# A change to a kernel

A Trainium2 kernel in raw Bass. Each change is traced through the code before it is run; then its result is given, and at the end why.

## The inputs

The reference program's inputs, by name, type and shape:

~~~text
r_dense: float32 [2048, 13]
r_s0: int32 [2048]
r_s1: int32 [2048]
r_s2: int32 [2048]
r_s3: int32 [2048]
r_s4: int32 [2048]
r_s5: int32 [2048]
r_s6: int32 [2048]
r_s7: int32 [2048]
L0_rec_E0: float32 [125000, 64]
L0_rec_E1: float32 [25000, 64]
L0_rec_E2: float32 [12500, 64]
L0_rec_E3: float32 [375, 64]
L0_rec_E4: float32 [375, 64]
L0_rec_E5: float32 [1000, 64]
L0_rec_E6: float32 [500, 64]
L0_rec_E7: float32 [100, 64]
L0_rec_w0: float32 [125000, 1]
L0_rec_w1: float32 [25000, 1]
L0_rec_w2: float32 [12500, 1]
L0_rec_w3: float32 [375, 1]
L0_rec_w4: float32 [375, 1]
L0_rec_w5: float32 [1000, 1]
L0_rec_w6: float32 [500, 1]
L0_rec_w7: float32 [100, 1]
L0_rec_wc0: float32 [140625, 1]
L0_rec_wc1: float32 [500000, 1]
L0_rec_Wd_deep: float32 [13, 64]
L0_rec_Wd_wide: float32 [13, 1]
L0_rec_W1: float32 [576, 512]
L0_rec_W2: float32 [512, 256]
L0_rec_W3: float32 [256, 1]
L0_rec_bias: float32 [1, 1]
~~~

## The kernel

This version passes the check below. Parts that the changes do not touch are left out, as marked.

~~~python
import numpy as np
import concourse.bass as bass
from concourse import mybir
from contextlib import ExitStack
P = 128
BATCH = 2048
D = 64
ND = 13
VOCABS = [125000, 25000, 12500, 375, 375, 1000, 500, 100]
H1, H2 = 512, 256
GATHERED = [0, 1, 2]
LOOKED_UP = [3, 4, 6, 7, 5]
FIELDS = GATHERED + LOOKED_UP
NG, NL, NF = len(GATHERED), len(LOOKED_UP), len(FIELDS)
ROW = D + 1
CROSSES = [(3, 4), (5, 6)]
NX = len(CROSSES)
TILES = BATCH // P
BLOCK = 512
BT = BLOCK // P
BLOCKS = BATCH // BLOCK
CHUNKS = [-(-VOCABS[f] // P) for f in LOOKED_UP]
CHUNK0 = [sum(CHUNKS[:i]) for i in range(NL)]
NCH = sum(CHUNKS)
GROUPS = [slice(0, CHUNK0[2]), slice(CHUNK0[2], CHUNK0[4]), slice(CHUNK0[4], NCH)]
CA = CHUNK0[2]
WCOLS = 32
PAIRS = [(0, 1), (2, 5), (3, 4), (6, 7)]
KB = len(PAIRS)
HOME = [next((g, p.index(f)) for g, p in enumerate(PAIRS) if f in p) for f in LOOKED_UP]
W1_ORDER = [2, 3, 1, 0]
M1, M2 = H1 // P, H2 // P
DENSE_AT = [0, 32, 64]
NROWS = DENSE_AT[-1] + ND
IDX_ROWS = NL * TILES
WARM_UP = 5
BUSY = 2
XROWS, XCOLS = VOCABS[CROSSES[0][0]], VOCABS[CROSSES[0][1]]
XPAD = XCOLS + XCOLS % 2
XCHUNKS = -(-XROWS // P)
XTILES = 8
XGROUPS = [range(t, min(t + BT, XTILES)) for t in range(0, XTILES, BT)]
ROUND = 1.5 * 2.0 ** 23
PAUSE, PAUSE_BESIDE_ONEHOTS = 320, 224
ONEHOT_BLOCKS = (1, 2, 3)
CROSSED = {(1, 1): [0], (1, 2): [1], (1, 3): [2], (2, 0): [3], (2, 2): [4], (2, 3): [5],
           (3, 0): [6], (3, 2): [7]}
CROSSED_TOGETHER = BT
def crossed(b, place):
    return CROSSED.get((b, place), [])
IO_ORDER = [("look", 0, i) for i in range(4)] + [("turn", 0, 1), ("look", 0, 4), ("wide", 0, 0)]
IO_ORDER += [("look", 1, 0), ("turn", 0, 0), ("look", 1, 1)]
for _b in range(1, BLOCKS):
    IO_ORDER += [("look", _b, 2), ("look", _b, 3)] + [("crossed", t, 0) for t in crossed(_b, 0)]
    if _b == 1:
        IO_ORDER += [("spread_row", q, 0) for q in range(len(XGROUPS))]
    IO_ORDER += [("look", _b, 4), ("turn", _b, 0)] + [("crossed", t, 0) for t in crossed(_b, 1)]
    IO_ORDER += [("wide", _b, 0), ("sum", _b - 1, 0), ("turn", _b, 1)]
    if _b + 1 < BLOCKS:
        IO_ORDER += [("look", _b + 1, 0)]
    IO_ORDER += [("crossed", t, 0) for t in crossed(_b, 2)]
    if _b + 1 < BLOCKS:
        IO_ORDER += [("look", _b + 1, 1)]
    IO_ORDER += [("crossed", t, 0) for t in crossed(_b, 3)]
IO_ORDER += [("last", BLOCKS - 1, 0)]
IO_AT = {use: k for k, use in enumerate(IO_ORDER)}
IO_BANKS = 3
ACT_OPS = {"look": 2, "wide": 1, "turn": 1, "spread_row": 1, "crossed": 0, "sum": 0, "last": 0}
DVE_OPS = {"look": 0, "wide": 0, "turn": 1, "spread_row": 0, "crossed": 1, "sum": 1, "last": 0}
def halves(use):
    return 2 if use[0] == "turn" and use[2] == 1 else 1
def act_count(k):
    return sum(ACT_OPS[use[0]] * halves(use) for use in IO_ORDER[:k + 1])
def dve_count(k):
    return sum(DVE_OPS[use[0]] * halves(use) for use in IO_ORDER[:k + 1])
def program(nc, index, dense_x_in, dense_s_in, big, small, small_w, wc, wc_rows, wd_rep_t, wd_wide, w1, w2, w3, bias, out):
    f32, bf16, f16, i32 = mybir.dt.float32, mybir.dt.bfloat16, mybir.dt.float16, mybir.dt.int32
    f32r = mybir.dt.float32r
    ALU, ACT, AX = mybir.AluOpType, mybir.ActivationFunctionType, mybir.AxisListType
    idx_dram = nc.dram_tensor("idx_dram", (BLOCKS, NL, BLOCK), f16, kind="Internal").ap()
    with ExitStack() as ctx:
        def sb(name, shape, dt):
            return ctx.enter_context(nc.sbuf_tensor(name, shape, dt))
        def pb(name, shape):
            return ctx.enter_context(nc.psum_tensor(name, shape, f32))
        def sem(name):
            return ctx.enter_context(nc.semaphore(name))
        idx_raw = sb("idx_raw", [P, NF, TILES], i32)
        idx_pair = sb("idx_pair", [P, NX, TILES], f32)
        idx_wrap = sb("idx_wrap", [P, NF + NX, TILES], f32)
        idx_sum = sb("idx_sum", [P, NF + NX, TILES], f32)
        vocab = sb("vocab", [P, NF + NX, TILES], f32)
        vocab_last = sb("vocab_last", [P, NF + NX, TILES], f32)
        idx_gather = sb("idx_gather", [P, NG, TILES], i32)
        idx_cross = sb("idx_cross", [P, NX, TILES], i32)
        idx_look = sb("idx_look", [P, BLOCKS, NL, BT], f16)
# ... lines 97 to 100 left out
        ident = sb("ident", [P, P], f32)
# ... lines 102 to 104 left out
        table_hl = sb("table_hl", [P, NCH, 2 * D], f32r)
# ... lines 106 to 108 left out
        onehot = sb("onehot", [P, NCH, BLOCK], f32r)
        cross_table = table[:].rearrange("p c d -> p (c d)")[:, 0:XCHUNKS * XPAD].rearrange("p (c k) -> p c k", k=XPAD)
        cross_hl = sb("cross_hl", [P, 2, XCHUNKS, XPAD], f32r)
# ... lines 112 to 115 left out
        row_onehot = sb("row_onehot", [P, XCHUNKS, CROSSED_TOGETHER * P], f32r)
# ... lines 117 to 120 left out
        dense_hl = sb("dense_hl", [NROWS, BLOCK], f32r)
# ... lines 122 to 124 left out
        wdense_hl = sb("wdense_hl", [NROWS, H1], f32r)
        w1d_sb = sb("w1d_sb", [D, H1], f32)
        w1_sb = sb("w1_sb", [P, KB, H1], f32)
        w1_hi = sb("w1_hi", [P, KB, H1], f32r)
        w1_lo = sb("w1_lo", [P, KB, H1], f32r)
# ... lines 130 to 136 left out
        xt_hi = [sb(f"xt_hi{h}", [P, KB, BLOCK], f32r) for h in range(2)]
        xt_lo = [sb(f"xt_lo{h}", [P, KB, BLOCK], f32r) for h in range(2)]
# ... lines 139 to 141 left out
        wide_deep_look = [sb(f"wide_deep_look{h}", [P, BLOCK], f32) for h in range(2)]
# ... lines 143 to 152 left out
        result = sb("result", [P, TILES], f32)
        io_ps = [pb(f"io_ps{k}", [P, BLOCK]) for k in range(IO_BANKS)]
        l1_ps = [pb(f"l1_ps{m}", [P, BLOCK]) for m in range(M1)]
        l2_ps = pb("l2_ps", [P, BLOCK])
        spread_ps = [l1_ps[0], l1_ps[1], l1_ps[2], io_ps[IO_BANKS - 1], l1_ps[3]]
        index_loaded = sem("index_loaded")
        table_loaded = [sem(f"table_loaded{k}") for k in range(len(GROUPS))]
# ... lines 160 to 183 left out
        row_index_ready = sem("row_index_ready")
        row_index_stored = sem("row_index_stored")
        index_spread = [sem(f"index_spread{b}") for b in range(BLOCKS)]
        index_turned, index_copied = sem("index_turned"), sem("index_copied")
        wdense_done, wdense_rounded, wdense_split = sem("wdense_done"), sem("wdense_rounded"), sem("wdense_split")
        table_high, table_low = sem("table_high"), sem("table_low")
        look_w_zeroed, look_w_ready = sem("look_w_zeroed"), sem("look_w_ready")
        dense_rounded, dense_split = sem("dense_rounded"), sem("dense_split")
        w1_high, w1_low = sem("w1_high"), sem("w1_low")
        w2_high, w2_low = sem("w2_high"), sem("w2_low")
        rows_gathered = [[sem(f"rows_gathered{b}_{k}") for k in range(2)] for b in range(BLOCKS)]
        cross_gathered = [sem(f"cross_gathered{c}") for c in range(NX)]
        paused = sem("paused")
        onehot_ready = sem("onehot_ready")
        io_full = sem("io_full")
        io_act = sem("io_act")
        io_dve = sem("io_dve")
        l1_done, l1_high, l1_low = sem("l1_done"), sem("l1_high"), sem("l1_low")
        l2_done, h2_ready = sem("l2_done"), sem("h2_ready")
        h2_used = sem("h2_used")
        last_done = sem("last_done")
        vector_step = sem("vector_step")
        result_ready = sem("result_ready")
        result_stored = sem("result_stored")
        pieces = [slice(0, 2 * P), slice(2 * P, 4 * P)]
        def parts(b, m):
            return range(len(pieces)) if (b, m) == (BLOCKS - 1, M2 - 1) else (None,)
        def samples(part):
            return slice(0, BLOCK) if part is None else pieces[part]
        def tiles_of(part):
            s = samples(part)
            return [slice(at, at + P) for at in range(s.start, s.stop, P)] if part == len(pieces) - 1 else [s]
        def l2_bank(part):
            return l2_ps if part is None else l1_ps[part]
        def io_bank(use):
            return io_ps[IO_AT[use] % IO_BANKS]
        def two_tiles(use, h):
            return io_bank(use)[h * D:(h + 1) * D, 0:BT // 2 * P].rearrange("d (s p) -> d s p", p=P)
        def every_other(x, h):
            return x[0:D, 1, :].rearrange("d (s h p) -> d s h p", h=2, p=P)[:, :, h, :]
        block = ctx.enter_context(nc.Block(no_gpsimd_drain=True))
        @block.sync
        def _(sp):
            sp.dma_start(idx_raw[:], index).then_inc(index_loaded, 16)
            def table_part(k):
                sp.dma_start(table[:, GROUPS[k]], small[:, GROUPS[k]]).then_inc(table_loaded[k], 16)
            def w1_part(g):
                sp.dma_start(w1_sb[:, g, :], w1[D + g * P:D + (g + 1) * P, :]).then_inc(w1_loaded[g], 16)
            table_part(0)
            w1_part(2)
            table_part(1)
            sp.dma_start(wd_rep[:], wd_rep_t).then_inc(wd_loaded, 16)
            sp.dma_start(w1d_sb[:], w1[0:D, :]).then_inc(wd_loaded, 16)
            table_part(2)
            w1_part(3)
            sp.dma_start(look_w[:], small_w).then_inc(look_w_loaded, 16)
            def dense_block(b):
                if b > 0:
                    sp.wait_ge(dense_split, b)
                sp.dma_start(dense_x[:], dense_x_in[:, b * BLOCK:(b + 1) * BLOCK]).then_inc(dense_loaded[b], 16)
            dense_block(0)
            sp.wait_ge(row_index_ready, 1)
            sp.dma_start(idx_dram.rearrange("b f (s p) -> (b f s) p", p=P), row_idx[:]).then_inc(row_index_stored, 16)
            for g in (1, 0):
                w1_part(g)
            def spread_block(b):
                sp.dma_start(idx_bc[:, b % (BLOCKS - 1)].rearrange("p f n -> p (f n)"),
                             idx_dram[b].rearrange("f n -> (f n)").unsqueeze(0).to_broadcast([P, NL * BLOCK]))\
                  .then_inc(index_spread[b], 16)
            sp.wait_ge(row_index_stored, 16)
            spread_block(1)
            sp.dma_start(w3_sb[:], w3).then_inc(w3_loaded, 16)
            sp.dma_start(bias_sb[:], bias.to_broadcast([P, 1])).then_inc(bias_loaded, 16)
            sp.dma_start(dense_s[:], dense_s_in).then_inc(dense_s_loaded, 16)
            sp.dma_start(wd_bc[:], wd_wide.to_broadcast([P, ND])).then_inc(wide_weight_loaded, 16)
            sp.wait_ge(index_spread[1], 16)
            sp.wait_ge(w1_low, 2)
            sp.dma_start(w2_sb, w2.rearrange("(k p) n -> p k n", p=P)).then_inc(w2_loaded, 16)
            dense_block(1)
            sp.wait_ge(rows_gathered[0][0], 16 * 2 * BT)
            sp.wait_ge(rows_gathered[0][1], 16 * BT)
            sp.wait_ge(table_low, len(GROUPS))
            sp.dma_start(cross_table, wc_rows).then_inc(cross_table_loaded, 16)
            sp.wait_ge(onehot_ready, NCH)
            for b in range(2, BLOCKS):
                spread_block(b)
            for b in range(2, BLOCKS):
                dense_block(b)
            sp.wait_ge(result_ready, 2)
            sp.dma_start(out, result[:]).then_inc(result_stored, 16)
            sp.wait_ge(result_stored, 16)
        @block.gpsimd
        def _(pool):
            nc.gpsimd.memset(zero[:], 0.0).then_inc(zero_ready, 1)
            nc.gpsimd.iota(row_id[:], pattern=[[P, max(CHUNKS)]], base=0, channel_multiplier=1,
                           allow_small_or_imprecise_dtypes=True).then_inc(row_id_ready, 1)
            nc.gpsimd.iota(col_id[:], pattern=[[1, XPAD]], base=0, channel_multiplier=0,
                           allow_small_or_imprecise_dtypes=True).then_inc(col_id_ready, 1)
            pool.wait_ge(zero_ready, 1)
            for m in (ident16, ident):
                nc.gpsimd.affine_select(out=m[:], in_=zero[:], compare_op=ALU.not_equal, fill=1.0, base=0,
                                        pattern=[[-1, P]], channel_multiplier=1).then_inc(ident_ready, 1)
            pool.wait_ge(ident_ready, 2)
            nc.gpsimd.memset(look_w_parts[:], 0.0).then_inc(look_w_zeroed, 1)
            nc.gpsimd.memset(ones[:], 1.0).then_inc(ones_ready, 1)
            def pause(n, columns):
                if n:
                    pool.wait_ge(paused, n)
                nc.gpsimd.memset(pause_sb[:, 0:columns], 0.0).then_inc(paused, 1)
            pool.wait_ge(gather_index_ready, 1)
            pauses = 0
            for b in range(BLOCKS):
                for fields in ([(2,), (0, 1)] if b == 0 else [(0, 1), (2,)]):
                    for t in range(b * BT, (b + 1) * BT):
                        for f in fields:
                            nc.gpsimd.indirect_dma_start(
                                out=x_two[:, t // 2, t % 2 * ROW:(t % 2 + 1) * ROW] if f == 2 else x_pair[:, t, f * ROW:(f + 1) * ROW],
                                out_offset=None, in_=big[f + t % 2 if f == 2 else f],
                                in_offset=bass.IndirectOffsetOnAxis(ap=idx_gather[:, f, t:t + 1], axis=0),
                            ).then_inc(rows_gathered[b][f // 2], 16)
                            if b > 0:
                                pause(pauses, PAUSE_BESIDE_ONEHOTS if b in ONEHOT_BLOCKS else PAUSE)
                                pauses += 1
            pool.wait_ge(cross_index_ready, 1)
            for c in range(NX):
                for t in range(XTILES if c == 0 else 0, TILES):
                    nc.gpsimd.indirect_dma_start(
                        out=cross[:, c, t:t + 1], out_offset=None, in_=wc[c],
                        in_offset=bass.IndirectOffsetOnAxis(ap=idx_cross[:, c, t:t + 1], axis=0),
                    ).then_inc(cross_gathered[c], 16)
                    if (c, t) != (NX - 1, TILES - 1):
                        pause(pauses, PAUSE)
                        pauses += 1
        @block.scalar
        def _(act):
            def copy_spread(i):
                act.wait_ge(index_turned, i + 1)
                nc.scalar.copy(idx_bc[:, 0, i, :], spread_ps[i][:]).then_inc(index_copied, 1)
            def dense_high(b):
                act.wait_ge(dense_loaded[b], 16)
                if b > 0:
                    act.wait_ge(l1_done, b * M1)
                nc.scalar.copy(dense_hl[:], dense_x[:]).then_inc(dense_rounded, 1)
            def copy_row(q):
                act.wait_ge(io_full, IO_AT["spread_row", q, 0] + 1)
                n = len(XGROUPS[q]) * P
                nc.scalar.copy(row_bc[:, q * BLOCK:q * BLOCK + n], io_bank(("spread_row", q, 0))[:, 0:n]).then_inc(io_act, 1)
            def looked(b, i):
                g, half = HOME[i]
                bank, to = io_bank(("look", b, i)), slice(half * D, (half + 1) * D)
                act.wait_ge(io_full, IO_AT["look", b, i] + 1)
                nc.scalar.copy(xt_hi[b % 2][to, g, :], bank[0:D, :]).then_inc(io_act, 1)
                nc.scalar.copy(xt_lo[b % 2][to, g, :], bank[D:2 * D, :]).then_inc(io_act, 1)
            def wide_looked(b):
                act.wait_ge(io_full, IO_AT["wide", b, 0] + 1)
                if b >= 2:
                    act.wait_ge(io_full, IO_AT["sum", b - 2, 0] + 1)
                nc.scalar.copy(wide_deep_look[b % 2][:], io_bank(("wide", b, 0))[:]).then_inc(io_act, 1)
            def turned_hi(b, g):
                use = ("turn", b, g)
                act.wait_ge(io_full, IO_AT[use] + 1)
                if g == 0:
                    nc.scalar.copy(xt_hi[b % 2][:, 0, :], io_bank(use)[:]).then_inc(io_act, 1)
                else:
                    for h in range(2):
                        nc.scalar.copy(every_other(xt_hi[b % 2], h), two_tiles(use, h)).then_inc(io_act, 1)
            def relu1(b, m):
                act.wait_ge(l1_done, b * M1 + m + 1)
                nc.scalar.activation(h1_hi[:, m, :], l1_ps[m][:], ACT.Relu).then_inc(l1_high, 1)
            def relu2(b, m):
                if b > 0:
                    act.wait_ge(h2_used, (b - 1) * M2 + m + 1)
                for part in parts(b, m):
                    act.wait_ge(l2_done, b * M2 + m + 1 + (part or 0))
                    for s in tiles_of(part):
                        nc.scalar.activation(h2[:, m, s], l2_bank(part)[:, s], ACT.Relu).then_inc(h2_ready, 1)
            def table_high_part(k):
                act.wait_ge(table_loaded[k], 16)
                nc.scalar.copy(table_hl[:, GROUPS[k], 0:D], table[:, GROUPS[k]]).then_inc(table_high, 1)
            def weight_high(g):
                act.wait_ge(w1_loaded[g], 16)
                nc.scalar.copy(w1_hi[:, g, :], w1_sb[:, g, :]).then_inc(w1_high, 1)
            act.wait_ge(warm_up_ready, 1)
            nc.scalar.copy(first_copy[:], zero16[:, 0:1])
# ... lines 368 to 384 left out
            act.wait_ge(wdense_done, 1)
            nc.scalar.copy(wdense_hl[:], l2_ps[0:NROWS, :]).then_inc(wdense_rounded, 1)
            turned_hi(0, 1)
            looked(0, 4)
# ... lines 389 to 396 left out
            for b in range(BLOCKS):
                for m in range(M1):
                    relu1(b, m)
                if b == 0:
                    act.wait_ge(cross_table_loaded, 16)
                    nc.scalar.copy(cross_hl[:, 0], cross_table).then_inc(cross_high, 1)
                relu2(b, 0)
                if b + 1 < BLOCKS:
# ... lines 405 to 420 left out
        def _(dve):
            steps = [0]
            def step(ins):
                steps[0] += 1
                ins.then_inc(vector_step, 1)
                dve.wait_ge(vector_step, steps[0])
            nc.vector.memset(zero16[:], 0.0).then_inc(warm_up_ready, 1)
            def of_field(x, k):
                if not NG <= k < NF:
                    return x[:, k, :]
                return x[:, NG:NF, :].rearrange("p f t -> p (f t)")\
                    .rearrange("p (b f s) -> p b f s", f=NL, s=BT)[:, :, k - NG, :]
# ... lines 433 to 436 left out
            def index_sum(src, lo, hi):
                step(nc.vector.scalar_tensor_tensor(out=idx_wrap[:, lo:hi], in0=src, scalar=0.0,
                                                    in1=vocab[:, lo:hi], op0=ALU.is_lt, op1=ALU.mult))
                step(nc.vector.tensor_tensor(idx_sum[:, lo:hi], idx_wrap[:, lo:hi], src, ALU.add))
            def index_clip(dst, lo, hi, ready):
                nc.vector.scalar_tensor_tensor(out=dst, in0=idx_sum[:, lo:hi], scalar=0.0,
                                               in1=vocab_last[:, lo:hi], op0=ALU.max,
                                               op1=ALU.min).then_inc(ready, 1)
            def build_onehot(b, i, chunks=None):
                every = range(CHUNKS[i]) if chunks is None else chunks
                if every[0] == 0:
                    if b == 0:
                        dve.wait_ge(index_copied, i + 1)
                    elif i == 0:
                        dve.wait_ge(index_spread[b], 16)
                        dve.wait_ge(io_full, IO_AT["wide", b - 1, 0] + 1)
                for c in every:
                    nc.vector.tensor_scalar(
                        onehot[:, CHUNK0[i] + c, :], idx_bc[:, b % (BLOCKS - 1), i, :], row_id[:, c:c + 1],
                        None, ALU.is_equal).then_inc(onehot_ready, 1)
            def weight_low(dst, src, hi, ready, count, done):
                dve.wait_ge(ready, count)
                nc.vector.tensor_tensor(dst, src, hi.bitcast(f32), ALU.subtract).then_inc(done, 1)
            def table_low_part(k):
                dve.wait_ge(table_high, k + 1)
                nc.vector.tensor_tensor(table_hl[:, GROUPS[k], D:], table[:, GROUPS[k]],
                                        table_hl[:, GROUPS[k], 0:D].bitcast(f32), ALU.subtract).then_inc(table_low, 1)
            def w1_low_part(q):
                g = W1_ORDER[q]
                weight_low(w1_lo[:, g, :], w1_sb[:, g, :], w1_hi[:, g, :], w1_high, q + 1, w1_low)
            def turned_lo(b, g):
                use = ("turn", b, g)
                if g == 0:
                    dve.wait_ge(io_act, act_count(IO_AT[use]))
                    nc.vector.tensor_tensor(xt_lo[b % 2][:, 0, :], io_bank(use)[:], xt_hi[b % 2][:, 0, :].bitcast(f32),
                                            ALU.subtract).then_inc(io_dve, 1)
                else:
                    for h in range(2):
                        dve.wait_ge(io_act, act_count(IO_AT[use]) - 1 + h)
                        nc.vector.tensor_tensor(every_other(xt_lo[b % 2], h), two_tiles(use, h),
                                                every_other(xt_hi[b % 2], h).bitcast(f32),
                                                ALU.subtract).then_inc(io_dve, 1)
            def dense_low(b):
                dve.wait_ge(dense_rounded, b + 1)
                low = slice(DENSE_AT[1], DENSE_AT[1] + ND)
                nc.vector.tensor_tensor(dense_hl[low, :], dense_x[low, :],
                                        dense_hl[low, :].bitcast(f32), ALU.subtract).then_inc(dense_split, 1)
            def wdense_low():
                dve.wait_ge(wdense_rounded, 1)
                low = slice(DENSE_AT[2], DENSE_AT[2] + ND)
                nc.vector.tensor_tensor(wdense_hl[low, :], l2_ps[low, :], wdense_hl[low, :].bitcast(f32),
                                        ALU.subtract).then_inc(wdense_split, 1)
            def dense_sum():
                dve.wait_ge(dense_s_loaded, 16)
                dve.wait_ge(wide_weight_loaded, 16)
                step(nc.vector.tensor_tensor(dense_prod, dense_s[:], wd_bc[:].unsqueeze(1).to_broadcast([P, TILES, ND]),
                                             ALU.mult))
                step(nc.vector.tensor_reduce(wide_dense[:], dense_prod, AX.X, ALU.add))
            def relu_lo(b, m):
                dve.wait_ge(l1_high, b * M1 + m + 1)
                nc.vector.scalar_tensor_tensor(out=h1_lo[:, m, :], in0=l1_ps[m][:], scalar=0.0,
                                               in1=h1_hi[:, m, :].bitcast(f32), op0=ALU.max,
                                               op1=ALU.subtract).then_inc(l1_low, 1)
            def weigh_first(b):
                if b == 0:
                    dve.wait_ge(w3_loaded, 16)
                dve.wait_ge(io_act, act_count(IO_AT["wide", b, 0]))
                dve.wait_ge(h2_ready, b * M2 + 1)
                nc.vector.scalar_tensor_tensor(out=wide_deep_look[b % 2][:], in0=h2[:, 0, :], scalar=w3_sb[:, 0:1],
                                               in1=wide_deep_look[b % 2][:], op0=ALU.mult, op1=ALU.add)\
                    .then_inc(h2_used, 1)
            def weigh_second(b):
                dve.wait_ge(h2_used, b * M2 + 1)
                for part in (None, ) if b + 1 < BLOCKS else (0,):
                    dve.wait_ge(h2_ready, b * M2 + 2 + (part or 0))
                    s = samples(part)
                    nc.vector.scalar_tensor_tensor(out=wide_deep_look[b % 2][:, s], in0=h2[:, 1, s], scalar=w3_sb[:, 1:2],
                                                   in1=wide_deep_look[b % 2][:, s], op0=ALU.mult, op1=ALU.add)\
                        .then_inc(h2_used, 1)
# ... lines 516 to 532 left out
            def build_row_onehot(q):
                dve.wait_ge(io_act, act_count(IO_AT["spread_row", q, 0]))
                if q > 0:
                    dve.wait_ge(io_full, IO_AT["crossed", XGROUPS[q][0] - 1, 0] + 1)
                n = len(XGROUPS[q]) * P
                for c in range(XCHUNKS):
                    nc.vector.tensor_scalar(row_onehot[:, c, 0:n], row_bc[:, q * BLOCK:q * BLOCK + n],
                                            row_id[:, c:c + 1], None, ALU.is_equal).then_inc(row_onehot_ready, 1)
            def take_crossed(t):
                use = ("crossed", t, 0)
                dve.wait_ge(io_full, IO_AT[use] + 1)
                if t == 0:
                    dve.wait_ge(col_id_ready, 1)
                else:
                    dve.wait_ge(io_dve, dve_count(IO_AT["crossed", t - 1, 0]))
                nc.vector.scalar_tensor_tensor(out=taken[:], in0=col_id[:], scalar=cross_col[:, t:t + 1],
                                               in1=io_bank(use)[:, 0:XPAD], op0=ALU.is_equal, op1=ALU.mult,
                                               accum_out=cross[:, 0, t:t + 1]).then_inc(io_dve, 1)
            def take_tiles(b, place):
                for t in crossed(b, place):
                    take_crossed(t)
                    if t % BT == BT - 1 and t + 1 < XTILES:
                        build_row_onehot((t + 1) // BT)
            def sum_deep(b):
                use = ("sum", b, 0)
                dve.wait_ge(io_full, IO_AT[use] + 1)
                nc.vector.tensor_reduce(deep[:, b * BT:(b + 1) * BT], io_bank(use)[:].rearrange("p (s k) -> p s k", k=P),
                                        AX.X, ALU.add).then_inc(io_dve, 1)
            def add_rows():
                for b in range(BLOCKS):
                    dve.wait_ge(rows_gathered[b][0], 16 * 2 * BT)
                    dve.wait_ge(rows_gathered[b][1], 16 * BT)
                step(nc.vector.tensor_reduce(wide[:], x_pair[:, :, 0:2 * ROW:2 * ROW - 1], AX.X, ALU.add))
                step(nc.vector.tensor_tensor(wide_rows[:].rearrange("p (s h) -> p s h", h=2),
                                             wide[:].rearrange("p (s h) -> p s h", h=2),
                                             x_two[:, :, 0:2 * ROW:2 * ROW - 1], ALU.add))
                step(nc.vector.tensor_tensor(wide_rows[:], wide_rows[:], wide_dense[:], ALU.add))
            def add_wide():
                dve.wait_ge(bias_loaded, 16)
                dve.wait_ge(cross_gathered[0], 16 * (TILES - XTILES))
                dve.wait_ge(io_dve, dve_count(IO_AT["crossed", XTILES - 1, 0]))
                step(nc.vector.scalar_tensor_tensor(out=wide_bias[:], in0=cross[:, 0, :], scalar=bias_sb[:, 0:1],
                                                    in1=wide_rows[:], op0=ALU.add, op1=ALU.add))
# ... lines 576 to 650 left out
            step(nc.vector.tensor_tensor(wide_cross[:], wide_bias[:], cross[:, 1, :], ALU.add))
            nc.vector.tensor_tensor(result[:, 0:TILES - BT], wide_cross[:, 0:TILES - BT], deep[:], ALU.add)\
                .then_inc(result_ready, 1)
            dve.wait_ge(last_done, 1)
            nc.vector.tensor_tensor(result[:, TILES - BT:], wide_cross[:, TILES - BT:],
                                    io_bank(("last", BLOCKS - 1, 0))[:, 0:BT], ALU.add).then_inc(result_ready, 1)
        @block.tensor
        def _(pe):
            def io_free(use):
                k = IO_AT[use]
                if k >= IO_BANKS:
                    pe.wait_ge(io_act, act_count(k - IO_BANKS))
                    if dve_count(k - IO_BANKS):
                        pe.wait_ge(io_dve, dve_count(k - IO_BANKS))
            def spread_index(i):
                for s in range(BT):
                    last = nc.tensor.matmul(spread_ps[i][:, s * P:(s + 1) * P],
                                            idx_look[:, 0, i, s:s + 1].to_broadcast([P, P]), ident16[:],
                                            start=True, stop=True)
                last.then_inc(index_turned, 1)
            def look_up(b, i):
                use = ("look", b, i)
                io_free(use)
                if (b, i) == (0, IO_BANKS - 1):
                    pe.wait_ge(index_copied, IO_BANKS + 1)
                if b == 0 and i in (0, 2, 4):
                    pe.wait_ge(table_low, 1 + i // 2)
                for c in range(CHUNK0[i], CHUNK0[i] + CHUNKS[i]):
                    pe.wait_ge(onehot_ready, b * NCH + c + 1)
                    last = nc.tensor.matmul(io_bank(use)[:], table_hl[:, c, :], onehot[:, c, :],
                                            start=c == CHUNK0[i], stop=c == CHUNK0[i] + CHUNKS[i] - 1)
                last.then_inc(io_full, 1)
            def look_up_wide(b):
                use, groups = ("wide", b, 0), P // WCOLS
                io_free(use)
                if b == 0:
                    pe.wait_ge(look_w_ready, 1)
                for c in range(NCH):
                    at = c % groups * WCOLS
                    last = nc.tensor.matmul(io_bank(use)[at:at + WCOLS, :], look_w_parts[:, c, :],
                                            onehot[:, c, :].bitcast(bf16)[:, 1::2],
                                            start=c < groups, stop=c >= NCH - groups)
                last.then_inc(io_full, 1)
            def turn(b, g):
                use = ("turn", b, g)
                pe.wait_ge(rows_gathered[b][g], 16 * BT * (2 - g))
                io_free(use)
                for s in range(BT if g == 0 else BT // 2):
                    rows = x_pair[:, b * BT + s] if g == 0 else x_two[:, b * BT // 2 + s]
                    last = nc.tensor.transpose(io_bank(use)[:, s * P:(s + 1) * P], rows[:, 1:1 + 2 * D], ident[:])
                last.then_inc(io_full, 1)
            def spread_row(q):
                use = ("spread_row", q, 0)
                if q == 0:
                    pe.wait_ge(cross_row_ready, 1)
                io_free(use)
                for k, t in enumerate(XGROUPS[q]):
                    last = nc.tensor.matmul(io_bank(use)[:, k * P:(k + 1) * P],
                                            cross_row[:, t:t + 1].to_broadcast([P, P]), ident16[:],
                                            start=True, stop=True)
                last.then_inc(io_full, 1)
            def look_up_crossed(t):
                use = ("crossed", t, 0)
                io_free(use)
                if t == 0:
                    pe.wait_ge(cross_low, 1)
                if t % BT == 0:
                    pe.wait_ge(row_onehot_ready, XCHUNKS * (t // BT + 1))
                for c in range(XCHUNKS):
                    for part in range(2):
                        last = nc.tensor.matmul(io_bank(use)[:, 0:XPAD], row_onehot[:, c, t % BT * P:(t % BT + 1) * P],
                                                cross_hl[:, part, c, :], start=c + part == 0,
                                                stop=c + part == XCHUNKS)
                last.then_inc(io_full, 1)
            def product(dst, w_hi, w_lo, a_hi, a_lo, start, stop):
                nc.tensor.matmul(dst, w_hi, a_hi, start=start, stop=False)
                nc.tensor.matmul(dst, w_hi, a_lo, start=False, stop=False)
                return nc.tensor.matmul(dst, w_lo, a_hi, start=False, stop=stop)
            def layer1_high_first(g, banks):
                k = IO_AT[("look", 0, 1) if g == 2 else ("turn", 0, g)]
                pe.wait_ge(io_act, act_count(k) - (1 if g == 2 else 0))
                pe.wait_ge(w1_high, W1_ORDER.index(g) + 1)
                for m in banks:
                    nc.tensor.matmul(l1_ps[m][:], w1_hi[:, g, m * P:(m + 1) * P], xt_hi[0][:, g, :], start=g == 2, stop=False)
                pe.wait_ge(w1_low, W1_ORDER.index(g) + 1)
                for m in banks:
                    nc.tensor.matmul(l1_ps[m][:], w1_lo[:, g, m * P:(m + 1) * P], xt_hi[0][:, g, :], start=False, stop=False)
                if g == 2:
                    pe.wait_ge(io_act, act_count(k))
                else:
                    pe.wait_ge(io_dve, dve_count(k))
                for m in banks:
                    last = nc.tensor.matmul(l1_ps[m][:], w1_hi[:, g, m * P:(m + 1) * P], xt_lo[0][:, g, :],
                                            start=False, stop=g == 0)
                    if g == 0:
                        last.then_inc(l1_done, 1)
            def layer1(b, g, banks=range(M1)):
                final = 0 if b == 0 else 1
                if g == 2:
                    pe.wait_ge(io_act, act_count(IO_AT["look", b, 1]))
                elif g == 3:
                    pe.wait_ge(io_act, act_count(IO_AT["look", b, 3]))
                else:
                    pe.wait_ge(io_dve, dve_count(IO_AT["turn", b, g]))
                if g == 1:
                    pe.wait_ge(io_act, act_count(IO_AT["look", b, 4]))
                if b == 0:
                    pe.wait_ge(w1_low, W1_ORDER.index(g) + 1)
                for m in banks:
                    c = slice(m * P, (m + 1) * P)
                    if g == 2 and b > 0:
                        pe.wait_ge(l1_low, (b - 1) * M1 + m + 1)
                    if g == 2 and b == 0 and m == M1 - 1:
                        pe.wait_ge(index_copied, NL)
                    last = product(l1_ps[m][:], w1_hi[:, g, c], w1_lo[:, g, c], xt_hi[b % 2][:, g, :],
                                   xt_lo[b % 2][:, g, :], g == 2, g == final)
                    if g == final:
                        last.then_inc(l1_done, 1)
            def dense(b):
                pe.wait_ge(dense_split, b + 1)
                if b == 0:
                    pe.wait_ge(wdense_split, 1)
                for m in range(M1):
                    nc.tensor.matmul(l1_ps[m][:], wdense_hl[:, m * P:(m + 1) * P], dense_hl[:],
                                     start=False, stop=False)
            def layer2(b, m, part=None):
                if part is None:
                    if b == 0 and m == 0:
                        pe.wait_ge(w2_low, 1)
                    if b or m:
                        pe.wait_ge(h2_ready, b * M2 + m)
                else:
                    pe.wait_ge(l1_low, b * M1 + part + 1)
                c, s = slice(m * P, (m + 1) * P), samples(part)
                for k in range(M1):
                    if m == 0:
                        pe.wait_ge(l1_low, b * M1 + k + 1)
                    last = product(l2_bank(part)[:, s], w2_hi[:, k, c], w2_lo[:, k, c], h1_hi[:, k, s],
                                   h1_lo[:, k, s], k == 0, k == M1 - 1)
                last.then_inc(l2_done, 1)
            def turn_deep(b):
                use = ("sum", b, 0)
                pe.wait_ge(h2_used, (b + 1) * M2)
                io_free(use)
                for s in range(BT):
                    last = nc.tensor.transpose(io_bank(use)[:, s * P:(s + 1) * P],
                                               wide_deep_look[b % 2][:, s * P:(s + 1) * P], ident[:])
                last.then_inc(io_full, 1)
            def layer3_sum(b, part, first):
                use = ("last", b, 0)
                pe.wait_ge(h2_used, b * M2 + 1 + (part == 0))
                if first:
                    pe.wait_ge(ones_ready, 1)
                    io_free(use)
                s = samples(part)
                for at in range(s.start, s.stop, P):
                    last = nc.tensor.matmul(io_bank(use)[:, at // P:at // P + 1], wide_deep_look[b % 2][:, at:at + P],
                                            ones[:], start=first and at == s.start, stop=False)
            def layer3_weigh(b, part):
                use = ("last", b, 0)
                for k, s in enumerate(tiles_of(part)):
                    pe.wait_ge(h2_ready, b * M2 + 2 + part + k)
                    at = s.start // P
                    last = nc.tensor.matmul(io_bank(use)[:, at:at + 1], h2[:, 1, s], w3_sb[:, 1:2],
                                            start=False, stop=at == BT - 1)
                last.then_inc(last_done, 1)
            def keep_busy(n, bank):
                for _ in range(n):
                    nc.tensor.matmul(bank[:], zero16[:, 0:P], zero16[:], start=True, stop=True)
            pe.wait_ge(warm_up_ready, 1)
            keep_busy(WARM_UP, io_ps[1])
# ... lines 822 to 824 left out
            spread_index(1)
            nc.tensor.matmul(l2_ps[0:IDX_ROWS, 0:P], idx_look[:].rearrange("p b f s -> p (b f s)"), ident16[:],
                             start=True, stop=True).then_inc(row_index_turned, 1)
            for i in range(2, NL):
                spread_index(i)
# ... lines 830 to 833 left out
            pe.wait_ge(row_index_ready, 1)
            nc.tensor.matmul(l2_ps[0:NROWS, :], wd_rep[:], w1d_sb[:], start=True, stop=True).then_inc(wdense_done, 1)
            look_up(0, 2)
            layer1_high_first(2, range(0, 2))
            look_up(0, 3)
            layer1(0, 2, range(2, M1))
            turn(0, 1)
            look_up(0, 4)
            layer1(0, 3)
            look_up_wide(0)
            layer1(0, 1)
            look_up(1, 0)
            turn(0, 0)
            dense(0)
            look_up(1, 1)
            layer1_high_first(0, range(0, 2))
            layer1(0, 0, range(2, M1))
            for b in range(BLOCKS - 1):
                layer2(b, 0)
                look_up(b + 1, 2)
                look_up(b + 1, 3)
                layer1(b + 1, 2)
                for t in crossed(b + 1, 0):
                    look_up_crossed(t)
                if b == 0:
                    for q in range(len(XGROUPS)):
                        spread_row(q)
                layer2(b, 1)
                look_up(b + 1, 4)
                turn(b + 1, 0)
                layer1(b + 1, 3)
# ... lines 865 to 871 left out
                if b + 2 < BLOCKS:
                    look_up(b + 2, 0)
                for t in crossed(b + 1, 2):
                    look_up_crossed(t)
                if b + 2 < BLOCKS:
                    look_up(b + 2, 1)
                layer1(b + 1, 1)
                for t in crossed(b + 1, 3):
                    look_up_crossed(t)
            layer2(BLOCKS - 1, 0)
            for part in parts(BLOCKS - 1, 1):
                layer2(BLOCKS - 1, 1, part)
            layer3_sum(BLOCKS - 1, 0, True)
            layer3_sum(BLOCKS - 1, 1, False)
            layer3_weigh(BLOCKS - 1, 1)
def kernel(**inputs):
    import concourse.bacc as bacc
    from concourse.bass_utils import run_bass_kernel_spmd
    a = {k: np.ascontiguousarray(v) for k, v in inputs.items()}
    rows = []
    for f, ahead in ((0, True), (1, False), (2, True), (2, False)):
        row = [a[f"L0_rec_w{f}"], a[f"L0_rec_E{f}"]]
        rows.append(np.concatenate(row if ahead else row[::-1], axis=1))
    index = np.stack([a[f"r_s{f}"].reshape(TILES, P) for f in FIELDS])
    index[NG:] = index[NG:].reshape(NL, BLOCKS, BT, P).transpose(1, 0, 2, 3).reshape(NL, TILES, P)
    def padded(name, f):
        return np.pad(a[f"L0_rec_{name}{f}"], ((0, -VOCABS[f] % P), (0, 0)))
    def by_kind(x, axis):
        gap = [(0, 0), (0, 0)]
        gap[axis] = (0, DENSE_AT[1] - ND)
        apart = np.pad(x, gap)
        return np.concatenate([apart] * (len(DENSE_AT) - 1) + [x], axis=axis)
    small = np.concatenate([padded("E", f) for f in LOOKED_UP])
    small_w = np.concatenate([padded("w", f) for f in LOOKED_UP])
# ... lines 906 to 919 left out
    }
    for k, r in enumerate(rows):
        arrays[f"rows{k}"] = r
    for c in range(NX):
        arrays[f"wc{c}"] = a[f"L0_rec_wc{c}"]
    by_row = np.pad(a["L0_rec_wc0"].reshape(XROWS, XCOLS), ((0, -XROWS % P), (0, XPAD - XCOLS)))
    arrays["wc_rows"] = by_row.reshape(XCHUNKS, P, XPAD).transpose(1, 0, 2)
    arrays = {f"in_{k}_dram": np.ascontiguousarray(v) for k, v in arrays.items()}
    nc = bacc.Bacc("TRN2", target_bir_lowering=False, num_devices=1)
    ap = {k: nc.dram_tensor(k, v.shape, mybir.dt.from_np(v.dtype), kind="ExternalInput").ap()
          for k, v in arrays.items()}
    out = nc.dram_tensor("out_dram", (P, TILES), mybir.dt.float32, kind="ExternalOutput").ap()
    def one(name):
        return ap[f"in_{name}_dram"]
# ... lines 934 to 939 left out
~~~

## The check

Each version is built for the chip and then run in the instruction-level simulator with its race detector on. The run must end, and the outputs must be finite and agree with the reference within bounds. A version can fail by a data race, a semaphore race, a deadlock, NaN or inf, wrong values, a read of memory that it has not written, or a refusal by the build. The simulator fills memory that was never written with NaN and refuses most reads of bytes that still belong to an earlier tile.

## Change 1, to the kernel above

~~~diff
--- before.py
+++ after.py
@@ -38,16 +38,17 @@
 XROWS, XCOLS = VOCABS[CROSSES[0][0]], VOCABS[CROSSES[0][1]]
 XPAD = XCOLS + XCOLS % 2
 XCHUNKS = -(-XROWS // P)
-XTILES = 8
+XTILES = 7
 XGROUPS = [range(t, min(t + BT, XTILES)) for t in range(0, XTILES, BT)]
 ROUND = 1.5 * 2.0 ** 23
-PAUSE, PAUSE_BESIDE_ONEHOTS = 320, 224
-ONEHOT_BLOCKS = (1, 2, 3)
+PAUSE = 160
+PACE, PACED_FROM = 6.5, 60
 CROSSED = {(1, 1): [0], (1, 2): [1], (1, 3): [2], (2, 0): [3], (2, 2): [4], (2, 3): [5],
-           (3, 0): [6], (3, 2): [7]}
+           (3, 1): [6]}
 CROSSED_TOGETHER = BT
 def crossed(b, place):
     return CROSSED.get((b, place), [])
+RELEASED = (BLOCKS - 1) * BT * NG + NX * TILES - XTILES
 IO_ORDER = [("look", 0, i) for i in range(4)] + [("turn", 0, 1), ("look", 0, 4), ("wide", 0, 0)]
 IO_ORDER += [("look", 1, 0), ("turn", 0, 0), ("look", 1, 1)]
 for _b in range(1, BLOCKS):
@@ -193,7 +194,7 @@
         w2_high, w2_low = sem("w2_high"), sem("w2_low")
         rows_gathered = [[sem(f"rows_gathered{b}_{k}") for k in range(2)] for b in range(BLOCKS)]
         cross_gathered = [sem(f"cross_gathered{c}") for c in range(NX)]
-        paused = sem("paused")
+        paused, gather_released = sem("paused"), sem("gather_released")
         onehot_ready = sem("onehot_ready")
         io_full = sem("io_full")
         io_act = sem("io_act")
@@ -291,29 +292,31 @@
                     pool.wait_ge(paused, n)
                 nc.gpsimd.memset(pause_sb[:, 0:columns], 0.0).then_inc(paused, 1)
             pool.wait_ge(gather_index_ready, 1)
-            pauses = 0
+            pauses, released = 0, 0
             for b in range(BLOCKS):
                 for fields in ([(2,), (0, 1)] if b == 0 else [(0, 1), (2,)]):
                     for t in range(b * BT, (b + 1) * BT):
                         for f in fields:
+                            if b > 0:
+                                released += 1
+                                pool.wait_ge(gather_released, released)
                             nc.gpsimd.indirect_dma_start(
                                 out=x_two[:, t // 2, t % 2 * ROW:(t % 2 + 1) * ROW] if f == 2 else x_pair[:, t, f * ROW:(f + 1) * ROW],
                                 out_offset=None, in_=big[f + t % 2 if f == 2 else f],
                                 in_offset=bass.IndirectOffsetOnAxis(ap=idx_gather[:, f, t:t + 1], axis=0),
                             ).then_inc(rows_gathered[b][f // 2], 16)
-                            if b > 0:
-                                pause(pauses, PAUSE_BESIDE_ONEHOTS if b in ONEHOT_BLOCKS else PAUSE)
+                            if (b, f) == (0, 0) or (b, f) == (0, 1):
+                                pause(pauses, PAUSE)
                                 pauses += 1
             pool.wait_ge(cross_index_ready, 1)
             for c in range(NX):
                 for t in range(XTILES if c == 0 else 0, TILES):
+                    released += 1
+                    pool.wait_ge(gather_released, released)
                     nc.gpsimd.indirect_dma_start(
                         out=cross[:, c, t:t + 1], out_offset=None, in_=wc[c],
                         in_offset=bass.IndirectOffsetOnAxis(ap=idx_cross[:, c, t:t + 1], axis=0),
                     ).then_inc(cross_gathered[c], 16)
-                    if (c, t) != (NX - 1, TILES - 1):
-                        pause(pauses, PAUSE)
-                        pauses += 1
         @block.scalar
         def _(act):
             def copy_spread(i):
@@ -662,6 +665,13 @@
                     pe.wait_ge(io_act, act_count(k - IO_BANKS))
                     if dve_count(k - IO_BANKS):
                         pe.wait_ge(io_dve, dve_count(k - IO_BANKS))
+            work, released = [0.0], [0]
+            def count(ins, products=1.0, free=False):
+                work[0] += products
+                if free and work[0] >= PACED_FROM + PACE * released[0] and released[0] < RELEASED:
+                    released[0] += 1
+                    ins.then_inc(gather_released, 1)
+                return ins
             def spread_index(i):
                 for s in range(BT):
                     last = nc.tensor.matmul(spread_ps[i][:, s * P:(s + 1) * P],
@@ -677,8 +687,9 @@
                     pe.wait_ge(table_low, 1 + i // 2)
                 for c in range(CHUNK0[i], CHUNK0[i] + CHUNKS[i]):
                     pe.wait_ge(onehot_ready, b * NCH + c + 1)
-                    last = nc.tensor.matmul(io_bank(use)[:], table_hl[:, c, :], onehot[:, c, :],
-                                            start=c == CHUNK0[i], stop=c == CHUNK0[i] + CHUNKS[i] - 1)
+                    ends = c == CHUNK0[i] + CHUNKS[i] - 1
+                    last = count(nc.tensor.matmul(io_bank(use)[:], table_hl[:, c, :], onehot[:, c, :],
+                                                  start=c == CHUNK0[i], stop=ends), free=not ends)
                 last.then_inc(io_full, 1)
             def look_up_wide(b):
                 use, groups = ("wide", b, 0), P // WCOLS
@@ -690,6 +701,7 @@
                     last = nc.tensor.matmul(io_bank(use)[at:at + WCOLS, :], look_w_parts[:, c, :],
                                             onehot[:, c, :].bitcast(bf16)[:, 1::2],
                                             start=c < groups, stop=c >= NCH - groups)
+                    count(last, 1 / groups)
                 last.then_inc(io_full, 1)
             def turn(b, g):
                 use = ("turn", b, g)
@@ -697,7 +709,8 @@
                 io_free(use)
                 for s in range(BT if g == 0 else BT // 2):
                     rows = x_pair[:, b * BT + s] if g == 0 else x_two[:, b * BT // 2 + s]
-                    last = nc.tensor.transpose(io_bank(use)[:, s * P:(s + 1) * P], rows[:, 1:1 + 2 * D], ident[:])
+                    last = count(nc.tensor.transpose(io_bank(use)[:, s * P:(s + 1) * P], rows[:, 1:1 + 2 * D], ident[:]),
+                                 0.5)
                 last.then_inc(io_full, 1)
             def spread_row(q):
                 use = ("spread_row", q, 0)
@@ -718,30 +731,35 @@
                     pe.wait_ge(row_onehot_ready, XCHUNKS * (t // BT + 1))
                 for c in range(XCHUNKS):
                     for part in range(2):
-                        last = nc.tensor.matmul(io_bank(use)[:, 0:XPAD], row_onehot[:, c, t % BT * P:(t % BT + 1) * P],
-                                                cross_hl[:, part, c, :], start=c + part == 0,
-                                                stop=c + part == XCHUNKS)
+                        ends = c + part == XCHUNKS
+                        last = count(nc.tensor.matmul(io_bank(use)[:, 0:XPAD],
+                                                      row_onehot[:, c, t % BT * P:(t % BT + 1) * P],
+                                                      cross_hl[:, part, c, :], start=c + part == 0, stop=ends),
+                                     0.75, free=not ends)
                 last.then_inc(io_full, 1)
             def product(dst, w_hi, w_lo, a_hi, a_lo, start, stop):
-                nc.tensor.matmul(dst, w_hi, a_hi, start=start, stop=False)
-                nc.tensor.matmul(dst, w_hi, a_lo, start=False, stop=False)
-                return nc.tensor.matmul(dst, w_lo, a_hi, start=False, stop=stop)
+                columns = dst.shape[-1] / BLOCK
+                count(nc.tensor.matmul(dst, w_hi, a_hi, start=start, stop=False), columns, free=True)
+                count(nc.tensor.matmul(dst, w_hi, a_lo, start=False, stop=False), columns, free=True)
+                return count(nc.tensor.matmul(dst, w_lo, a_hi, start=False, stop=stop), columns)
             def layer1_high_first(g, banks):
                 k = IO_AT[("look", 0, 1) if g == 2 else ("turn", 0, g)]
                 pe.wait_ge(io_act, act_count(k) - (1 if g == 2 else 0))
                 pe.wait_ge(w1_high, W1_ORDER.index(g) + 1)
                 for m in banks:
-                    nc.tensor.matmul(l1_ps[m][:], w1_hi[:, g, m * P:(m + 1) * P], xt_hi[0][:, g, :], start=g == 2, stop=False)
+                    count(nc.tensor.matmul(l1_ps[m][:], w1_hi[:, g, m * P:(m + 1) * P], xt_hi[0][:, g, :],
+                                           start=g == 2, stop=False), free=True)
                 pe.wait_ge(w1_low, W1_ORDER.index(g) + 1)
                 for m in banks:
-                    nc.tensor.matmul(l1_ps[m][:], w1_lo[:, g, m * P:(m + 1) * P], xt_hi[0][:, g, :], start=False, stop=False)
+                    count(nc.tensor.matmul(l1_ps[m][:], w1_lo[:, g, m * P:(m + 1) * P], xt_hi[0][:, g, :],
+                                           start=False, stop=False), free=True)
                 if g == 2:
                     pe.wait_ge(io_act, act_count(k))
                 else:
                     pe.wait_ge(io_dve, dve_count(k))
                 for m in banks:
-                    last = nc.tensor.matmul(l1_ps[m][:], w1_hi[:, g, m * P:(m + 1) * P], xt_lo[0][:, g, :],
-                                            start=False, stop=g == 0)
+                    last = count(nc.tensor.matmul(l1_ps[m][:], w1_hi[:, g, m * P:(m + 1) * P], xt_lo[0][:, g, :],
+                                                  start=False, stop=g == 0))
                     if g == 0:
                         last.then_inc(l1_done, 1)
             def layer1(b, g, banks=range(M1)):
@@ -771,8 +789,8 @@
                 if b == 0:
                     pe.wait_ge(wdense_split, 1)
                 for m in range(M1):
-                    nc.tensor.matmul(l1_ps[m][:], wdense_hl[:, m * P:(m + 1) * P], dense_hl[:],
-                                     start=False, stop=False)
+                    count(nc.tensor.matmul(l1_ps[m][:], wdense_hl[:, m * P:(m + 1) * P], dense_hl[:],
+                                           start=False, stop=False), free=True)
             def layer2(b, m, part=None):
                 if part is None:
                     if b == 0 and m == 0:
@@ -793,8 +811,8 @@
                 pe.wait_ge(h2_used, (b + 1) * M2)
                 io_free(use)
                 for s in range(BT):
-                    last = nc.tensor.transpose(io_bank(use)[:, s * P:(s + 1) * P],
-                                               wide_deep_look[b % 2][:, s * P:(s + 1) * P], ident[:])
+                    last = count(nc.tensor.transpose(io_bank(use)[:, s * P:(s + 1) * P],
+                                                     wide_deep_look[b % 2][:, s * P:(s + 1) * P], ident[:]), 0.5)
                 last.then_inc(io_full, 1)
             def layer3_sum(b, part, first):
                 use = ("last", b, 0)
@@ -849,6 +867,7 @@
             layer1_high_first(0, range(0, 2))
             layer1(0, 0, range(2, M1))
             for b in range(BLOCKS - 1):
+                print('W',b,work,released)
                 layer2(b, 0)
                 look_up(b + 1, 2)
                 look_up(b + 1, 3)
@@ -881,6 +900,7 @@
             layer2(BLOCKS - 1, 0)
             for part in parts(BLOCKS - 1, 1):
                 layer2(BLOCKS - 1, 1, part)
+            print('WORK', work, released, RELEASED)
             layer3_sum(BLOCKS - 1, 0, True)
             layer3_sum(BLOCKS - 1, 1, False)
             layer3_weigh(BLOCKS - 1, 1)
~~~

### Trace

1. The diff, hunk by hunk.
 - Constants: `XTILES` 8 to 7; `PAUSE` 160; `PACE, PACED_FROM = 6.5, 60`; the `CROSSED` map moves tile 6 to `(3, 1)` and drops tile 7; `RELEASED` is new.
 - Semaphore: `gather_released` is new.
 - gpsimd: the gathers of blocks 1 to 3 and the cross gathers wait on `gather_released`. Pauses remain only for fields 0 and 1 of block 0.
 - tensor: `count` accumulates `work` and sometimes attaches an increment. It wraps `look_up`, `look_up_wide`, `turn`, `look_up_crossed`, `product`, `layer1_high_first`, `dense` and `turn_deep`.
 - Two `print` lines.

2. `XTILES = 7`. `XGROUPS` becomes [0..3], [4..6]. `spread_row(1)` writes 3*128 = 384 columns; `copy_row(1)` reads `[:, 0:n]` with n = 384; `build_row_onehot(1)` writes `[:, c, 0:384]`; tiles 4 to 6 read slices 0 to 2. Every byte read is written. The Pool gathers tiles 7..15 of cross 0, which is 9, and `add_wide` waits `16 * (TILES - XTILES)` = 144. `take_crossed` writes columns 0..6, disjoint from the gathers. The lines of cross_indices are left out.

3. Does moving tile 6 break the bank rotation? `IO_ORDER` is rebuilt from `crossed`, giving block 3 as look 2, look 3, look 4, turn 0, crossed 6, wide, sum 2, turn 1. The waits in `io_free` use `act_count` and `dve_count` of the same list. Place 1 already served tile 0 in block 1 between turn 0 and wide, so the generic walk has that place. The PE lines 865 to 871 are left out; the order list fixes what they must contain. `io_free` closes bank reuse.

4. Pause buffer. In block 0, fields (2,) come first without a pause; then 8 gathers each call `pause(pauses, PAUSE)` with n = 0..7. Call n waits `paused >= n`, so memsets on `pause_sb` are ordered. 160 columns is fewer than before.

5. Increments: can one instruction carry two? In `look_up` and `look_up_crossed` only `free=not ends` may release, while `last.then_inc(io_full, 1)` sits on the end. In `product` the third matmul is not free, and only that one is returned for `l1_done` or `l2_done`. `dense` carries no other increment. `layer1_high_first` leaves its last group unfree. No doubling arises. Only PE increments `gather_released` and only Pool waits on it, by rising counts, so no wait can be met by the wrong increment.

6. How many releases does Pool need? Blocks 1 to 3 have 12 gathers each, 36. Cross gathers are 9 + 16 = 25. The last wait is `pool.wait_ge(gather_released, 61)`. `RELEASED = 3*4*3 + 2*16 - 7 = 61` agrees.

7. How many releases does PE give? Release r+1 needs `work[0] >= 60 + 6.5 * r` on a free matmul. First trips: `CHUNKS` is [3, 3, 4, 1, 8], sum 19. Work: looks 0 and 1 give 6; look 2 makes 10; `layer1_high_first(2, 2 banks)` 16; look 3 17; `layer1(0, 2)` on two banks 23; `turn(0, 1)` 24; look 4 32; `layer1(0, 3)` 44; wide 19/4 = 4.75 makes 48.75; `layer1(0, 1)` 60.75. The look of block 1 field 0 makes 63.75, turn 65.75, dense 69.75, look 72.75, layer 1 group 0 84.75. The first release comes at about 60.

8. Does any turn wait for a gather not yet released? `turn(1, 0)` needs 8 gathers, threshold 60 + 7*6.5 = 105.5. Before it the work is 84.75 + 12 + 4 + 1 + 12 + 12 + 8 = 133.75. `turn(1, 1)` needs 12, threshold 131.5, already passed. Block 1 ends near 203 and `turn(2, 0)` comes at about 259.5; it needs 20, threshold 183.5. `turn(2, 1)` needs 24, threshold 209.5. `turn(3, 0)` needs 32, threshold 261.5, with work beyond 321. `turn(3, 1)` needs 36, threshold 287.5. No cycle in the middle of the kernel.

9. The last trip, total work over the kernel:
 - layer 1: 4 groups * 4 banks * 3 products * 4 blocks = 192.
 - dense: 4 * 4 = 16, sum 208.
 - layer 2: 24 * 3 blocks + 12 for the last block's m = 0 + two parts of 256 columns. Each part is 4 * 3 * 0.5 = 6, so 12. Total 96, sum 304.
 - look-ups: 19 * 4 = 76, sum 380.
 - wide: 4.75 * 4 = 19, sum 399.
 - turns: (2 + 1) * 4 = 12, sum 411.
 - `turn_deep` for blocks 0 to 2: 2 * 3 = 6, sum 417.
 - crossed: 7 tiles * 6 matmuls * 0.75 = 31.5, sum 448.5.
 All values are multiples of 0.25, so no rounding enters.

10. Question: does release 61 occur? It needs `work[0] >= 60 + 6.5 * 60` = 450. The total is 448.5. Release 60 needs 60 + 6.5 * 59 = 443.5. Before the last part the work is 442.5; its first matmul makes 443.0, its second, which is free, makes 443.5 and releases number 60. The remaining matmuls end at 448.5 and nothing reaches 450. `layer3_sum` and `layer3_weigh` are not counted, and no loop afterwards issues the remainder.

11. Could the left-out PE lines hold further counted work? Lines 865 to 871 are seven lines, and the needed calls are the crossed loop of place 1 (two lines), wide, `turn_deep`, turn 1, dense and `layer1(b + 1, 0)`, all already in the sum. Lines 822 to 824 and 830 to 833 stand among `spread_index` and the first two looks, also summed. `keep_busy`, `spread_index` and `spread_row` are uncounted. The sum is complete on that reading; a margin of 1.5 would need another counted call.

12. Consequence: Pool issues cross gather (1, 14) after release 60 and then sits at `wait_ge(gather_released, 61)` before gather (1, 15). That gather's increment of `cross_gathered[1]` never comes. Pool's own stream cannot end, whatever the other engines do; the final sum reads all of `cross[:, 1, :]`, which must wait for it.

13. Remaining places: the prints act only at build time, `released` in the tensor function is a list separate from the Pool's integer, and one more semaphore is small against the 256 on the core, of which some are reserved.

14. Weighing: no race was found in the rebuilt rotation or the pauses. The shortfall of one release, 60 against 61, is fixed when the program is built and holds on every schedule. The forecast is a hang at the Pool's last wait.

Verdict before the run: it deadlocks (chance of passing: 4 in 100).

### Result

The version deadlocked.

~~~text
DeadlockException: Deadlock detected!
simulate(): machine quiescent with 8 timeline(s) still parked — deadlock:
  Core 0: PL is stuck at I-401 (RegisterMove, just before kernel.py:316): gather_released (Sem167) is 60 and must be >= 61. Everything found on this core that adds to it has run; PE I-1747 (Matmult, kernel.py:743) is the last in program order.
  Core 0: PE is stuck at I-1783 (EventSemaphore): barrier_Pool_Activation_PE_DVE_SP_release (Sem97) is 0 and must be >= 1. PL I-1789 (EventSemaphore, just after kernel.py:316) would add 4, but comes 4 instructions after I-401, where PL is stuck.
  Core 0: DVE is stuck at I-915 (TensorTensor, kernel.py:654): cross_gathered1 (Sem165) is 240 and must be >= 256. PL I-402 (DMACopy, kernel.py:316) would add 16, but comes 1 instruction after I-401, where PL is stuck.
  Core 0: SP is stuck at I-89 (DMACopy, kernel.py:274): result_ready (Sem180) is 0 and must be >= 2. DVE I-917 (TensorTensor, kernel.py:655) would add 1, but comes 1 instruction after I-915, where DVE is stuck; 1 more instruction would add to it.
  Core 0: ACT is stuck at I-1781 (EventSemaphore): barrier_Pool_Activation_PE_DVE_SP_release (Sem97) is 0 and must be >= 1. PL I-1789 (EventSemaphore, just after kernel.py:316) would add 4, but comes 4 instructions after I-401, where PL is stuck.
~~~

## Trying a fix

Step 10 found this fault: `gather_released` is 60 where Pool waits for 61, so `cross_gathered1` stops at 240 of 256. The repair tried here brings the 61st threshold below PE's counted total of 448.5. `PACE` sets it: 6.25 puts it at 435 and spares extra releases.

~~~diff
--- before.py
+++ after.py
@@ -43,5 +43,5 @@
 ROUND = 1.5 * 2.0 ** 23
 PAUSE = 160
-PACE, PACED_FROM = 6.5, 60
+PACE, PACED_FROM = 6.25, 60
 CROSSED = {(1, 1): [0], (1, 2): [1], (1, 3): [2], (2, 0): [3], (2, 2): [4], (2, 3): [5],
            (3, 1): [6]}
~~~

Release 61 now needs 60 + 6.25 * 60 = 435, which a free matmul in the fourth product of `layer2(BLOCKS - 1, 0)` reaches at 435.5. The cap `RELEASED` stays 61. Releases only come earlier, and the gathers write separate columns, so nothing printed depends on a late one. The remaining risk is a second fault in the final sums and output store, which the hang hid; those lines are almost unchanged. Chance of passing: 93 in 100.

The patched version passed the check.

The run confirms that the lower threshold ends the hang and that the final sums and the store pass (the patched version was not run on a chip). The patch cures the fault and gives up only a little spacing between releases. "Releases only come earlier" is too strong: the first keeps its threshold of 60, and the others come no later. The work of 435.5 rests, like step 11, on a reading of the left-out PE lines 865 to 871. By the printed code, issuing the one missing release after the last product would also mend it (not run).

## Why change 1 failed

The number of releases is fixed when the PE program is built, by `work[0] >= PACED_FROM + PACE * released[0]` on a free matmul, so the counted work has to reach the threshold of Pool's last wait. Before the change Pool paced itself: each `pause` but the first waited on `paused`, which Pool's own memsets raised. A chip would hang too: the Trainium skill's page on debugging hangs names unsatisfiable semaphore waits as a cause (not run).

The trace in hindsight. The forecast was right, and step 10 decided it. Step 8 is false in "`turn(2, 0)` comes at about 259.5": 203 + 12 + 4 + 1 + 12 + 4.5 + 12 + 8 = 256.5; its conclusion stands, since the threshold is 183.5. Step 1's "Pauses remain" is loose: in the loop over blocks the earlier code paused only for `b > 0`, so the pauses of block 0 are new; step 4 orders them rightly. Step 11 rested on left-out PE lines and step 12 on an unseen DVE wait; the result bears out both. The patched version passed with only the pace changed.

To carry over. When one engine's instruction stream releases another's by a work threshold at build time, add up the whole counted work and compare the last threshold that an eligible instruction can reach with the number of waits.
